# A change to a kernel

A Trainium2 kernel in Tile. Each change is traced through the code before it is run; then its result is given, and at the end why.

## The inputs

From the reference program:

~~~python
kernel_name = 'mk_gnn_preln_d1_gnn_r8_49c34e'
_drawn_inputs = setup_inputs
def setup_inputs(seed: int=0):
    np.random.seed(seed)
    _w = jnp.asarray
    def _rec_inputs():
        import jax
        import jax.numpy as jnp
        _gk = jax.random.key(seed)
        x = -0.000202 + 1 * jax.random.normal(jax.random.fold_in(_gk, 1), (12500, 128), jnp.float32)
        _s = jax.random.randint(jax.random.fold_in(_gk, 2), (200000,), 0, 12500, jnp.int32)
        _d = jax.random.randint(jax.random.fold_in(_gk, 3), (200000,), 0, 12500, jnp.int32)
        _loop = jnp.arange(12500, dtype=jnp.int32)
        src = jnp.concatenate([_s, _d, _loop])
        dst = jnp.concatenate([_d, _s, _loop])
        _o = jnp.argsort(dst, stable=True)
        src = src[_o]
        dst = dst[_o]
        edge_attr_64 = 0.000155561 + 1.00019 * jax.random.normal(jax.random.fold_in(_gk, 11), (412500, 64), jnp.float32)
        return (x, src, dst, edge_attr_64)
    x, src, dst, edge_attr_64 = _rec_inputs()
    def _L0_gnn_setup():
        import jax, jax.numpy as jnp
        import numpy as np
        N_NODES, N_EDGES = (6250, 75000)
        NODE_DIM, EDGE_DIM = (128, 64)
        H, HD = (4, 32)
        key = jax.random.key(seed)
        k = jax.random.split(key, 6)
        node_features = jax.random.normal(k[0], (N_NODES, NODE_DIM), jnp.float32)
        edge_indices = jax.random.randint(k[1], (2, N_EDGES), 0, N_NODES, jnp.int32)
        edge_features = jax.random.normal(k[2], (N_EDGES, EDGE_DIM), jnp.float32)
        W_node = jax.random.normal(k[3], (H * HD, NODE_DIM), jnp.float32) / np.sqrt(NODE_DIM).astype(np.float32)
        W_edge = jax.random.normal(k[4], (H * HD, EDGE_DIM), jnp.float32) / np.sqrt(EDGE_DIM).astype(np.float32)
        a = jax.random.normal(k[5], (H, 3 * HD), jnp.float32)
        return {'node_features': node_features, 'edge_indices': edge_indices, 'edge_features': edge_features, 'W_node': W_node, 'W_edge': W_edge, 'a': a}
    _L0_gnn_all = _L0_gnn_setup()
    _L0_gnn_in = {k: v for k, v in _L0_gnn_all.items() if k in ('W_node', 'W_edge', 'a')}
    del _L0_gnn_all
    return {'x': x, 'src': src, 'dst': dst, 'edge_attr_64': edge_attr_64, 'L0_gnn_W_node': _L0_gnn_in['W_node'], 'L0_gnn_W_edge': _L0_gnn_in['W_edge'], 'L0_gnn_a': _L0_gnn_in['a']}
def setup_inputs(seed=0):
    import zlib
    import numpy as np
    out = dict(_drawn_inputs(seed))
    spreads = {}
    factors = {}
    for name, (base, spread) in spreads.items():
        noise = np.random.default_rng([zlib.crc32(name.encode()), seed]).standard_normal(out[name].shape)
        drawn = base * np.exp(spread * noise) if base else spread * noise
        out[name] = jnp.asarray(drawn.astype(out[name].dtype))
    for name, factor in factors.items():
        out[name] = (out[name] * factor).astype(out[name].dtype)
    return out
~~~

## The kernel

This version passes the check below. Parts that the changes do not touch are left out, as marked.

~~~python
import itertools
from contextlib import ExitStack
import concourse.bass as bass
import concourse.tile as tile
from concourse import mybir
from concourse.bass import ds
from concourse.masks import make_identity
from concourse._compat import with_exitstack
F32 = mybir.dt.float32
BF16 = mybir.dt.bfloat16
I32 = mybir.dt.int32
AF = mybir.ActivationFunctionType
OP = mybir.AluOpType
AX = mybir.AxisListType
ENG = mybir.EngineType
P = 128
N = 12500
D = 128
E = 412500
K = 64
H = 4
HD = D // H
T = 7
CE = T * P
CT = 2 * T
NCH = -(-E // CE)
LAST = -(-(E - (NCH - 1) * CE) // P)
SB = 4
CB = 2 * SB
NBT = -(-NCH // CB)
NSC = NBT * SB
NC2 = NSC * 2
COLS = NSC * CT
HALF = 4 * P
MB = 2
MC = MB * CB
W = 32
NB = -(-N // P)
NQ = NB * (P // W)
GB = 7
XB = 9
XS = 3
FH = 2 * H
HB = HD + 1
ROW = FH + H * HB
R = CB * H
NQT = P // R
STOPS = (0, 18, 37)
AW = HD + 3
BUF = max(CE, MC * 2 * AW, CB * H * AW)
BANKS = 2
BIG = 2.0**100
EPS = 1e-5
def tiles_of(sc):
    return [T if c < NCH - 1 else max(LAST, 4) for c in (2 * sc, 2 * sc + 1) if c < NCH]
def filled(sc):
    return [T if c < NCH - 1 else LAST for c in (2 * sc, 2 * sc + 1) if c < NCH]
def parts():
    got, b0 = [], 0
    for n in [GB] * 13 + [3, NB - 13 * GB - 3]:
        last = (b0 + n) * P + 2 * W
        b = next((b for b in range(MB - 1, NBT, MB) if (b + 1) * CB * CE * N >= last * E), NBT - 1)
        got.append((b0, n, b if b0 + n < NB else NBT - 1))
        b0 += n
    return got
def groups_of(n):
    if n <= 4:
        return [(0, n, 0)]
    return [(0, 4, 0), (n - 4, 4, n - 4)]
@with_exitstack
def kernel_body(
# ... lines 72 to 82 left out
):
    nc = tc.nc
    NG = -(-NC2 // P)
    const = ctx.enter_context(tc.tile_pool(name="const", bufs=1))
    dram = ctx.enter_context(tc.tile_pool(name="dram", bufs=1, space=bass.MemoryType.DRAM))
    table = dram.tile([NB * P, ROW], F32, name="table")
    pens = dram.tile([NC2, CE + 1], F32, name="pens")
    ident = const.tile([P, P], F32, name="ident")
    make_identity(nc, ident)
    rsame = const.tile([P, W], F32, name="rsame")
    tsel = const.tile([P, P // W], F32, name="tsel")
    riota = const.tile([P, W], F32, name="riota")
    nc.gpsimd.iota(riota, pattern=[[1, W]], base=0, channel_multiplier=0,
                   allow_small_or_imprecise_dtypes=True)
    eps = const.tile([P, 1], F32, name="eps")
    nc.vector.memset(eps, EPS)
    rcol = const.tile([P, 1], F32, name="rcol")
    floor = const.tile([P, NC2], F32, name="floor")
    acc = const.tile([P, NQ, AW], F32, name="acc")
    lastm = const.tile([P, NC2, 2], F32, name="lastm")
    new = const.tile([P, NC2], F32, name="new")
    nid = const.tile([P, NC2 // 4], F32, name="nid")
    q0 = const.tile([1, NC2], I32, name="q0")
    least_i = const.tile([1, NC2], I32, name="least_i")
    wa3 = const.tile([P, SB, R], F32, name="wa3")
    tn = const.tile([P, NB, H], F32, name="tn")
    ext = const.tile([P, NG, 2], F32, name="ext")
    base = const.tile([1, NC2], F32, name="base")
    bad = const.tile([1, NC2], F32, name="bad")
    left_row = const.tile([1, NSC], F32, name="left_row")
    down = const.tile([1, NSC], F32, name="down")
    nc.gpsimd.iota(down, pattern=[[-1, NSC]], base=NSC, channel_multiplier=0,
                   allow_small_or_imprecise_dtypes=True)
    total = const.tile([1, 1], I32, name="total")
    twb = const.tile([P, 2, 2, R], F32, name="twb")
    nc.gpsimd.memset(twb, 0.0)
    gate = const.tile([P, 1], F32, name="gate")
    rhs_bufs = []
    for i in range(3):
        r = const.tile([P, T, H, AW], F32, name=f"rhs{i}")
        nc.gpsimd.memset(r[:, :, :, HD + 1:], 1.0)
        rhs_bufs.append(r)
    carry_m = const.tile([P, 1], F32, name="carry_m")
    nc.gpsimd.memset(carry_m, 0.0)
    carry = const.tile([P, AW - 1], F32, name="carry")
    nc.gpsimd.memset(carry, 0.0)
    indices = ctx.enter_context(tc.tile_pool(name="indices", bufs=3))
    def index(b):
        got = []
        for what, name in ((src, "src"), (dst, "dst")):
            t = indices.tile([P, SB * CT], I32, name=name)
            nc.sync.dma_start(t, what[:, b * SB * CT:(b + 1) * SB * CT])
            got.append(t)
        return got
    with (
        tc.manual_schedule(),
        tc.tile_pool(name="prep1", bufs=1) as p1,
        tc.tile_pool(name="prep2", bufs=2) as p2,
        tc.tile_pool(name="prep_ps", bufs=2, space=bass.MemoryType.PSUM) as pps,
    ):
        wn = p1.tile([P, D], F32, name="wn")
        nc.scalar.dma_start(wn, w_node)
        we = p1.tile([P, 2, K], F32, name="we")
        for s in range(2):
            nc.scalar.dma_start(we[:, s, :], w_edge)
        ac = p1.tile([P, 3], F32, name="ac")
        nc.scalar.dma_start(ac, a_col)
        dchs = []
        for g in range(NG):
            n = min(P, NC2 - g * P)
            dch = p1.tile([P, CE], I32, name=f"dch{g}")
            nc.scalar.dma_start(dch[:n, :], dstc[g * P:g * P + n, :])
            dchs.append(dch)
        pid = p1.tile([P, 1], I32, name="pid")
        nc.gpsimd.iota(pid, pattern=[[0, 1]], base=0, channel_multiplier=1)
        pr = p1.tile([P, 2], I32, name="pr")
        nc.vector.tensor_scalar(pr[:, 0:1], pid, W - 1, None, op0=OP.bitwise_and)
        nc.vector.tensor_scalar(pr[:, 1:2], pid, 5, None, op0=OP.arith_shift_right)
        prf = p1.tile([P, 2], F32, name="prf")
# ... lines 162 to 164 left out
        nc.vector.tensor_scalar(rsame, riota, rcol, None, op0=OP.is_equal)
        a_diag = p1.tile([P, 3, H], F32, name="a_diag")
        nc.vector.tensor_tensor(a_diag, ac[:, :, None].to_broadcast([P, 3, H]),
                                tsel[:, None, :].to_broadcast([P, 3, H]), op=OP.mult)
        wall = p1.tile([P, ROW], F32, name="wall")
        pw = pps.tile([P, D], F32, name="pw", bufs=1)
# ... lines 171 to 174 left out
        pa = pps.tile([P, FH], F32, name="pw", bufs=1)
        nc.tensor.matmul(pa, wn, a_diag[:, 0:2, :].rearrange("p j h -> p (j h)"), start=True, stop=True)
        nc.vector.tensor_copy(wall[:, :FH], pa)
        pe = pps.tile([P, H], F32, name="pw", bufs=1)
# ... lines 179 to 185 left out
        def extent(g):
            n = min(P, NC2 - g * P)
            dch = dchs[g]
            rise = p2.tile([P, CE - 1], I32, name="rise", bufs=NG)
            nc.gpsimd.tensor_tensor(rise[:n, :], dch[:n, 1:], dch[:n, :CE - 1], op=OP.subtract)
            pen = p2.tile([P, CE + 1], F32, name="pen", bufs=NG)
# ... lines 192 to 203 left out
        def load_rows(b0):
            n = min(XB, NB - b0)
            full = min(n, (N - b0 * P) // P)
            xg = p2.tile([P, XB, D], F32, name="xg", bufs=4)
            nc.sync.dma_start(xg[:, :full, :],
                              x[b0 * P:(b0 + full) * P, :].rearrange("(b p) d -> p b d", p=P))
            if full < n:
                nc.vector.memset(xg[:, full, :], 0.0)
                rest = N - (b0 + full) * P
                nc.sync.dma_start(xg[:rest, full, :], x[(b0 + full) * P:N, :])
            return b0, n, xg
        def split(b0, n, xg):
            rows = p2.tile([P, XB, ROW], F32, name="rows")
            for i0 in range(0, n, XS):
                u = Rows()
                u.b0, u.m = b0 + i0, min(XS, n - i0)
                u.x, u.rows = xg[:, i0:i0 + u.m, :], rows[:, i0:i0 + u.m, :]
                u.last = (b0, n, rows) if i0 + u.m == n else None
                yield u
        def all_rows():
            starts = list(range(0, NB, XB))
            loads = [load_rows(b0) for b0 in starts[:3]]
            for i in range(len(starts)):
                yield from split(*loads[i])
                if i + 3 < len(starts):
                    loads.append(load_rows(starts[i + 3]))
        def measure(u):
            u.mv = p2.tile([P, XS, 2], F32, name="mv", bufs=4)
            for i in range(u.m):
                stats = p2.tile([P, 6], F32, name="stats")
                nc.vector.bn_stats(stats, u.x[:, i, :])
                nc.vector.bn_aggr(u.mv[:, i, :], stats)
        def deviate(u):
            u.rstd = p2.tile([P, XS], F32, name="rstd", bufs=4)
            nc.scalar.activation(u.rstd[:, :u.m], u.mv[:, :u.m, 1], AF.Sqrt, bias=eps)
            nc.vector.reciprocal(u.rstd[:, :u.m], u.rstd[:, :u.m])
            u.shift = p2.tile([P, XS], F32, name="shift", bufs=4)
            nc.vector.scalar_tensor_tensor(u.shift[:, :u.m], u.mv[:, :u.m, 0], -1.0, u.rstd[:, :u.m],
                                           op0=OP.mult, op1=OP.mult)
        def normalize(u):
            u.hn = p2.tile([P, XS, D], F32, name="hn", bufs=3)
            for i in range(u.m):
                nc.scalar.activation(u.hn[:, i, :], u.x[:, i, :], AF.Relu, scale=u.rstd[:, i:i + 1],
                                     bias=u.shift[:, i:i + 1])
        def turn(u):
            pt = pps.tile([P, XS, P], F32, name="pt")
            for i in range(u.m):
                nc.tensor.transpose(pt[:, i, :], u.hn[:, i, :], ident)
            u.hT = p2.tile([P, XS, P], F32, name="hT", bufs=3)
            nc.vector.tensor_copy(u.hT[:, :u.m, :], pt[:, :u.m, :])
        def project(u):
            u.ph = pps.tile([P, XS, ROW], F32, name="ph")
            for i in range(u.m):
                nc.tensor.matmul(u.ph[:, i, :], u.hT[:, i, :], wall, start=True, stop=True)
        def keep_rows(u):
            nc.scalar.copy(u.rows, u.ph[:, :u.m, :])
            nc.vector.memset(u.rows[:, :, FH:].rearrange("p b (h k) -> p b h k", h=H)[:, :, :, HD], 1.0)
            nc.vector.tensor_copy(tn[:, u.b0:u.b0 + u.m, :], u.ph[:, :u.m, H:FH])
            if u.last:
                b0, n, rows = u.last
                nc.scalar.dma_start(table[b0 * P:(b0 + n) * P, :].rearrange("(b p) c -> p b c", p=P),
                                    rows[:, :n, :])
# ... lines 266 to 296 left out
        pb = [pps.tile([P, NC2], F32, name=f"pb{k}", bufs=1) for k in range(2)]
# ... lines 298 to 302 left out
        low = p1.tile([P, NC2], F32, name="low")
        nc.vector.tensor_copy(low, pb[0])
        top = p1.tile([P, NC2], F32, name="top")
        nc.vector.tensor_tensor_scan(top, low, low, 0.0, op0=OP.max, op1=OP.max)
        off = p1.tile([P, NC2], F32, name="off")
# ... lines 308 to 312 left out
        bi = p1.tile([P, NC2], I32, name="bi")
        nc.vector.tensor_copy(bi, top)
        nc.vector.tensor_copy(least_i, bi[0:1, :])
        bl = p1.tile([P, NC2], I32, name="bl")
        nc.vector.tensor_scalar(bl, bi, 5, None, op0=OP.arith_shift_right)
        nc.vector.tensor_copy(q0, bl[0:1, :])
        qn = p1.tile([P, NC2], F32, name="qn")
        nc.vector.tensor_copy(qn, bl)
        bm = p1.tile([P, NC2], F32, name="bm")
        nc.vector.tensor_scalar(bl, bi, W - 1, None, op0=OP.bitwise_and)
        nc.vector.tensor_copy(bm, bl)
        later = p1.tile([P, NC2], F32, name="later")
# ... lines 325 to 328 left out
        last = p1.tile([P, NC2], F32, name="last")
        nc.vector.memset(last, 1.0)
        nc.vector.tensor_copy(last[:, :NCH - 1], new[:, 1:NCH])
        nc.vector.tensor_scalar(new[:, 1:], new[:, 1:], -BIG, None, op0=OP.mult)
        nc.vector.tensor_tensor(lastm[:, :, 1], last, later, op=OP.mult)
        nc.vector.tensor_tensor(lastm[:, :, 0], last, lastm[:, :, 1], op=OP.subtract)
        for a in range(4):
            r = slice(a * W, (a + 1) * W)
            nc.vector.tensor_scalar(nid[r, :], top[r, :].rearrange("p (b a) -> p b a", a=4)[:, :, a], rcol[r, :],
                                    None, op0=OP.add)
    stack = ctx.enter_context(ExitStack())
    work = stack.enter_context(tc.tile_pool(name="work", bufs=1))
    ps = stack.enter_context(tc.tile_pool(name="ps", bufs=1, space=bass.MemoryType.PSUM))
    bank = ps.tile([P, 2 * T * R + W + GB * 4], F32, name="exr")
    exr = [bank[:, k * T * R:(k + 1) * T * R].rearrange("p (t r) -> p t r", t=T) for k in range(2)]
    rows_ps = bank[:, 2 * T * R:2 * T * R + W]
    em_ps = bank[:, 2 * T * R + W:]
    nc.scalar.copy(rows_ps, riota)
    class Batch:
        pass
    def load(s):
        c0 = s.b * CB
        s.eft = work.tile([P, SB, CE], F32, name="eft")
        nc.sync.dma_start(s.eft, ef[s.b * SB:(s.b + 1) * SB, :, :].rearrange("j p e -> p j e"))
        s.mem = work.tile([P, 2, CE], F32, name="mem")
        for k in range(2):
            rows = dstc[c0 + 4 * k:c0 + 4 * k + 4, :]
            nc.sync.dma_start(s.mem[:, k, :].bitcast(I32), rows[:, None, :].to_broadcast([4, W, CE]))
        _, at = nc.values_load_multi_w_load_instructions(
            least_i[0:1, c0:c0 + CB], engines=[ENG.SP], min_val=0, max_val=NB * P - W,
            skip_runtime_bounds_check_because="a dst is at most N, and N + W at most NB * P")
        for i, v in enumerate(at):
            r = (i % 4) * W
            nc.sync.dma_start(twb[r:r + W, s.b % 2, i // 4, i * H:(i + 1) * H], table[ds(v, W), H:FH])
        s.hs = work.tile([P, SB * CT, ROW], F32, name="hs", bufs=2)
        s.tiles = []
        for t in range(T):
            for sc in range(s.b * SB, (s.b + 1) * SB):
                held = filled(sc) + [0, 0]
                for c in range(2):
                    i = (sc - s.b * SB) * CT + c * T + t
                    if t < held[c]:
                        s.tiles.append(i)
                    else:
                        nc.vector.memset(s.hs[:, i, :], 0.0)
    def gather(s, stop, sums=None):
        if sums is not None:
            nc.gpsimd.tensor_copy(gate, sums)
        i0 = STOPS[stop]
        i1 = STOPS[stop + 1] if stop + 1 < len(STOPS) else len(s.tiles)
        for i in s.tiles[i0:i1]:
            nc.gpsimd.indirect_dma_start(
                out=s.hs[:, i, :], out_offset=None, in_=table[:, :],
                in_offset=bass.IndirectOffsetOnAxis(ap=s.src[:, i:i + 1], axis=0))
    def load_pen(s):
        s.pen = work.tile([R, CE + 1], F32, name="pen")
        rows = pens[s.b * CB:(s.b + 1) * CB, :]
        nc.sync.dma_start(s.pen, rows[:, None, :].to_broadcast([CB, H, CE + 1]))
    def begin(s):
        for k in range(2):
            pair = 2 * s.b + k
            nc.vector.tensor_scalar(s.mem[:, k, :], s.mem[:, k, :].bitcast(I32), nid[:, pair:pair + 1], None,
                                    op0=OP.is_equal)
        s.z = ps.tile([R, CE], F32, name="z")
        for part in (slice(0, HALF), slice(HALF, CE)):
            for j in range(SB):
                nc.tensor.matmul(s.z[:, part], wa3[:, j, :], s.eft[:, j, part], start=(j == 0), stop=False)
        for part in (slice(0, HALF), slice(HALF, CE)):
            for k in range(2):
                nc.tensor.matmul(s.z[:, part], twb[:, s.b % 2, k, :], s.mem[:, k, part], start=False,
                                 stop=(k == 1))
        dk = work.tile([P, SB * CT], I32, name="dk")
        nc.vector.tensor_scalar(dk, s.dst, W - 1, None, op0=OP.bitwise_and)
        key = work.tile([P, SB * CT], F32, name="key")
        nc.vector.tensor_tensor(key.rearrange("p (c t) -> p c t", t=T), s.dst.rearrange("p (c t) -> p c t", t=T),
                                floor[:, s.b * CB:(s.b + 1) * CB, None].to_broadcast([P, CB, T]), op=OP.subtract)
        nc.vector.tensor_scalar(key, key, float(W), float(W), op0=OP.is_ge, op1=OP.mult)
        nc.vector.tensor_tensor(key, key, dk, op=OP.add)
        s.hot = []
        for j in range(SB):
            sc = s.b * SB + j
            if not tiles_of(sc):
                continue
            hot = work.tile([P, CT, W], F32, name="hot", bufs=4)
            nc.vector.tensor_tensor(hot, rows_ps[:, None, :].to_broadcast([P, CT, W]),
                                    key[:, j * CT:(j + 1) * CT, None].to_broadcast([P, CT, W]),
                                    op=OP.is_equal)
            s.hot.append(hot)
    def weigh(s):
        zst = work.tile([P, T, R], F32, name="zst")
        nc.vector.transpose(zst.rearrange("p t i -> p (t i)"),
                            s.hs.rearrange("p (q t) k -> p t q k", t=T)[:, :, :, :H])
        att = work.tile([P, BUF], F32, name="a")[:R, :CE]
        def grouped(what, g):
            return what.rearrange("r (t g i) -> r g t i", g=NQT, i=R)[:, g, :, :]
        for g in range(NQT):
            nc.vector.tensor_tensor(grouped(s.z, g), grouped(s.z, g), zst[g * R:(g + 1) * R, :, :], op=OP.add)
            nc.scalar.activation(grouped(att, g), grouped(s.z, g), AF.Identity, scale=0.2)
        nc.vector.tensor_tensor(s.z, s.z, att, op=OP.max)
        up = ps.tile([P, BANKS * 512], F32, name="up")[:R, :CE]
        nc.vector.tensor_tensor_scan(up, s.pen[:, :CE], s.z, 0.0, op0=OP.add, op1=OP.max)
        m = work.tile([P, BUF], F32, name="m")[:R, :CE]
        nc.vector.tensor_tensor_scan(m[:, ::-1], s.pen[:, CE:0:-1], up[:, ::-1], 0.0, op0=OP.add, op1=OP.max)
        nc.vector.tensor_tensor(att, s.z, m, op=OP.subtract)
        both = work.tile([P, 2, T, R], F32, name="both")
# ... lines 434 to 437 left out
                                           grouped(m, g), op0=OP.mult, op1=OP.mult)
        s.ex, s.mx = exr
        for k, what in enumerate(exr):
            nc.vector.transpose(what.rearrange("p t r -> p (t r)"),
                                both[:, k, :, :].rearrange("p t r -> p (t r)"))
    def scatter(s, follow):
        out = []
        for j in range(SB):
            sc = s.b * SB + j
            tiles = tiles_of(sc)
            if not tiles:
                continue
            pa = ps.tile([P, 2, H * AW], F32, name="pa", bufs=2)
            out.append((j, len(tiles), pa))
            for c, n in enumerate(tiles):
                q = 2 * j + c
                rhs = rhs_bufs[(2 * sc + c) % 3]
                nc.scalar.copy(rhs[:, :n, :, HD + 2], s.mx[:, :n, q * H:(q + 1) * H])
                i0 = j * CT + c * T
                nc.vector.tensor_tensor(
                    rhs[:, :n, :, :HB], s.hs[:, i0:i0 + n, FH:].rearrange("p t (h d) -> p t h d", h=H),
                    s.ex[:, :n, q * H:(q + 1) * H, None].to_broadcast([P, n, H, HB]), op=OP.mult)
                for i in range(n):
                    g = i % 4
                    nc.tensor.matmul(pa[g * W:(g + 1) * W, c, :], s.hot[j][:, c * T + i, :],
                                     rhs[:, i, :, :].rearrange("p h k -> p (h k)"),
                                     start=(i < 4), stop=(i + 4 >= n), tile_position=(0, g * W))
                if c == 0 and len(out) > 1:
                    keep(s, *out[-2])
                    follow(out[-2][0])
        keep(s, *out[-1])
    def keep(s, j, n, pa):
        nc.scalar.copy(s.pas[:, 2 * j:2 * j + n, :], pa[:, :n, :])
    merged = {}
    def collect(s):
        n = s.chunks
        t2 = ps.tile([P, CB, AW], F32, name="t2")
        for h in range(H):
            nc.tensor.matmul(t2[h * W:(h + 1) * W, :n, :], rsame, s.pas[:, :n, h * AW:(h + 1) * AW],
                             start=True, stop=True, tile_position=(0, h * W))
        k = s.b % MB
        if k == 0:
            merged["r"] = work.tile([P, AW, MC + 1], F32, name="r")
        at = 1 + k * CB
        nc.scalar.copy(merged["r"][:, :, at:at + n], t2[:, :n, :].rearrange("p c d -> p d c"))
    def merge(g, n):
        c0 = g * MC
        r = merged["r"]
        f = ps.tile([P, BANKS * 512], F32, name="up")[:, :(AW - 1) * (MC + 1)].rearrange("p (d c) -> p d c", d=AW - 1)
        nc.vector.memset(f[:, :, 0], 0.0)
        m = r[:, AW - 1, 1:n + 1]
        run = work.tile([P, MC + 1], F32, name="run")
        nc.vector.tensor_copy(run[:, 0:1], carry_m)
        mc = work.tile([P, MC], F32, name="mc")
        nc.vector.tensor_scalar(mc[:, :n], m, 0.0, None, op0=OP.max)
        nc.vector.tensor_tensor_scan(run[:, 1:n + 1], new[:, c0:c0 + n], mc[:, :n], run[:, 0:1],
                                     op0=OP.add, op1=OP.max)
        nc.vector.tensor_copy(carry_m, run[:, n:n + 1])
        dif = work.tile([P, 2, MC], F32, name="dif")
        nc.vector.tensor_tensor(dif[:, 0, :n], run[:, 0:n], run[:, 1:n + 1], op=OP.subtract)
        nc.vector.tensor_tensor(dif[:, 0, :n], dif[:, 0, :n], new[:, c0:c0 + n], op=OP.add)
        nc.vector.tensor_tensor(dif[:, 1, :n], m, run[:, 1:n + 1], op=OP.subtract)
        nc.scalar.activation(f[:, :HD + 1, 1:n + 1], dif[:, 0, None, :n].to_broadcast([P, HD + 1, n]), AF.Exp)
        scale = work.tile([P, MC], F32, name="scale")
        nc.scalar.activation(scale[:, :n], dif[:, 1, :n], AF.Exp)
        nc.vector.tensor_scalar(f[:, HD + 1, 1:n + 1], new[:, c0:c0 + n], 1.0 / BIG, 1.0, op0=OP.mult, op1=OP.add)
        nc.vector.tensor_copy(r[:, :AW - 1, 0], carry)
        part = r[:, :HD + 1, 1:n + 1]
        nc.vector.tensor_tensor(part, part, scale[:, None, :n].to_broadcast([P, HD + 1, n]), op=OP.mult)
        val = work.tile([P, CE], F32, name="up")[:, :(AW - 1) * (MC + 1)]
        val = val.rearrange("p (d c) -> p d c", d=AW - 1)
        if n < MC:
            nc.vector.memset(f[:, :, n + 1:], 0.0)
            nc.vector.memset(r[:, :, n + 1:], 0.0)
        nc.vector.tensor_tensor_scan(val.rearrange("p d c -> p (d c)"), f.rearrange("p d c -> p (d c)"),
                                     r[:, :AW - 1, :].rearrange("p d c -> p (d c)"), 0.0,
                                     op0=OP.mult, op1=OP.add)
        nc.vector.tensor_copy(carry, val[:, :, n])
        put = work.tile([P, BUF], F32, name="a")[:, :MC * 2 * AW].rearrange("p (c j d) -> p c j d", c=MC, j=2)
        here = ps.tile([P, MC, 2], F32, name="t2")[:, :n, :]
        nc.vector.tensor_copy(here, lastm[:, c0:c0 + n, :])
        nc.vector.tensor_tensor(put[:, :n, :, AW - 1], here, run[:, 1:n + 1, None].to_broadcast([P, n, 2]),
                                op=OP.mult)
        for k in range(2):
            nc.vector.tensor_tensor(put[:, :n, k, :AW - 1], val[:, :, 1:n + 1].rearrange("p d c -> p c d"),
                                    here[:, :, k:k + 1].to_broadcast([P, n, AW - 1]), op=OP.mult)
        for i0 in range(0, n, CB):
            k = min(CB, n - i0)
            _, got = nc.values_load_multi_w_load_instructions(
                q0[0:1, c0 + i0:c0 + i0 + k], engines=[ENG.DVE], min_val=0, max_val=NQ - 2,
                skip_runtime_bounds_check_because="a dst is at most N, so its column is at most N // W")
            for i, v in enumerate(got):
                cols = acc[:, ds(v, 2), :]
                nc.vector.tensor_tensor(cols, cols, put[:, i0 + i, :, :], op=OP.add)
    def count_windows():
        nc.vector.memset(ext[:, :, 1], 0.0)
        for g in range(NG):
            n = min(P, NC2 - g * P)
            dch = work.tile([P, CE], I32, name="up")
            nc.sync.dma_start(dch[:n, :], dstc[g * P:g * P + n, :])
            nc.vector.tensor_reduce(ext[:n, g, 1:2], dch[:n, :], AX.X, OP.max)
        far = work.tile([P, NG], I32, name="far")
        nc.vector.tensor_tensor(far, ext[:, :, 1], ext[:, :, 0], op=OP.subtract)
        nc.vector.tensor_scalar(far, far, 5, None, op0=OP.arith_shift_right)
        more = work.tile([P, NG], F32, name="more")
        nc.vector.tensor_copy(more, far)
        row = ps.tile([1, NC2], F32, name="t2")
        for g in range(NG):
            n = min(P, NC2 - g * P)
            nc.tensor.matmul(row[:, g * P:g * P + n], more[:n, g:g + 1], ident[:n, :n], start=True, stop=True)
        both = work.tile([1, NC2], F32, name="both")
        nc.vector.tensor_tensor(both, row, bad, op=OP.add)
        by_step = both.rearrange("p (s c) -> p s c", c=2)
        nc.vector.tensor_tensor(left_row, by_step[:, :, 0], by_step[:, :, 1], op=OP.max)
        sum_f = work.tile([1, 1], F32, name="sum_f")
        nc.vector.tensor_reduce(sum_f, left_row, AX.X, OP.add)
        need = work.tile([P, CE], F32, name="up")[0:1, :NC2]
        nc.vector.memset(need, 0.0)
        for b0, n, b in parts():
            c = (b + 1) * CB
            if c < NCH:
                nc.vector.memset(need[:, c:c + 1], float((b0 + n) * (P // W)))
        nc.vector.tensor_tensor(both, q0, need, op=OP.is_lt)
        more_f = work.tile([1, 1], F32, name="more_f")
        nc.vector.tensor_reduce(more_f, both, AX.X, OP.add)
        nc.vector.tensor_scalar(more_f, more_f, 1.0, None, op0=OP.min)
        nc.vector.tensor_tensor(total, more_f, sum_f, op=OP.max)
    def finish(pool, psum, tag, bufs, em, b0, n):
        q = slice(b0 * 4, (b0 + n) * 4)
        full = min(n, (N - b0 * P) // P)
        left = N - (b0 + full) * P
        xg = pool.tile([P, GB, D], F32, name="xg")
        nc.sync.dma_start(xg[:, :full, :], x[b0 * P:(b0 + full) * P, :].rearrange("(b p) d -> p b d", p=P))
        if full < n:
            nc.vector.memset(xg[:, full, :], 0.0)
            nc.sync.dma_start(xg[:left, full, :], x[(b0 + full) * P:N, :])
        em = em[:, :n * 4]
        nc.scalar.activation(em, acc[:, q, AW - 1], AF.Exp, scale=-1.0)
        rest = pool.tile([P, GB * 4], F32, name="rest")[:, :n * 4]
        nc.vector.tensor_scalar(rest, acc[:, q, HD + 1], -1.0, float(E), op0=OP.mult, op1=OP.add)
        nc.vector.tensor_tensor(em, em, rest, op=OP.mult)
        nc.vector.tensor_tensor(em, em, acc[:, q, HD], op=OP.add)
        nc.vector.reciprocal(em, em)
        wgt = pool.tile([P, BUF], F32, name="a")[:, :GB * 4 * HD].rearrange("p (q d) -> p q d", d=HD)
        nc.vector.tensor_tensor(wgt[:, :n * 4, :], acc[:, q, :HD], em[:, :, None].to_broadcast([P, n * 4, HD]),
                                op=OP.mult)
        w4 = wgt.rearrange("p (b s) d -> p b s d", s=4)
        for h in range(H):
            po = psum.tile([P, GB, HD], F32, name=tag, bufs=bufs)
            for s in range(4):
                nc.tensor.matmul(po[s * W:(s + 1) * W, :n, :], ident[h * W:(h + 1) * W, h * W:(h + 1) * W],
                                 w4[h * W:(h + 1) * W, :n, s, :], start=True, stop=True,
                                 tile_position=(h * W, s * W))
            cols = slice(h * HD, (h + 1) * HD)
            nc.vector.tensor_tensor(xg[:, :n, cols], po[:, :n, :], xg[:, :n, cols], op=OP.add)
        def store():
            nc.sync.dma_start(out[b0 * P:(b0 + full) * P, :].rearrange("(b p) d -> p b d", p=P), xg[:, :full, :])
            if full < n:
                nc.sync.dma_start(out[(b0 + full) * P:N, :], xg[:left, full, :])
        return store
    batches = {}
    def batch(b):
        if b not in batches:
            s = batches[b] = Batch()
            s.b = b
            s.chunks = min(CB, NCH - b * CB)
        return batches[b]
    stores = []
    with tc.manual_schedule():
        for b in range(-1, NBT):
            if b == -1:
                for k in range(2):
                    batch(k).src, batch(k).dst = early[k]
                load_pen(batch(0))
            elif b + 2 < NBT:
                batch(b + 2).src, batch(b + 2).dst = index(b + 2)
            if b + 1 < NBT:
                load(batch(b + 1))
                if b >= 1:
                    at = 1 + (b - 1) % MB * CB
                    gather(batch(b + 1), 0, merged["r"][:, 0, at:at + 1])
                else:
                    for k in range(len(STOPS) if b < 0 else 1):
                        gather(batch(b + 1), k)
            if b >= 0:
                s = batch(b)
                weigh(s)
                if b + 1 < NBT:
                    load_pen(batch(b + 1))
                for store in stores:
                    store()
                stores.clear()
                s.pas = work.tile([P, BUF], F32, name="m")[:, :CB * H * AW].rearrange("p (c k) -> p c k", c=CB)
                def follow(j):
                    if b + 1 < NBT and j in (0, 2):
                        gather(batch(b + 1), 1 + j // 2, s.pas[:, 2 * j, 0:1])
                scatter(s, follow)
            if b + 1 < NBT:
                begin(batch(b + 1))
            if b >= 0:
                collect(batch(b))
                if (b + 1) % MB == 0 or b == NBT - 1:
                    g = b // MB
                    merge(g, min(MC, NCH - g * MC))
                del batches[b]
            if b == 3:
                count_windows()
            for b0, n, last in parts():
                if last == b:
                    stores.append(finish(work, ps, "pa", 2, em_ps, b0, n))
        for store in stores:
            store()
    stack.close()
    stack = ctx.enter_context(ExitStack())
    work = stack.enter_context(tc.tile_pool(name="rest", bufs=1))
    ps = stack.enter_context(tc.tile_pool(name="rest_ps", bufs=1, space=bass.MemoryType.PSUM))
    def window():
        neg_big = work.tile([P, 1], F32, name="neg_big")
        nc.vector.memset(neg_big, -BIG)
        ones = work.tile([1, P], F32, name="ones")
        nc.vector.memset(ones, 1.0)
        rsum = work.tile([P, P // W, W], F32, name="rsum")
        nc.vector.tensor_copy(rsum, rsame[:, None, :].to_broadcast([P, P // W, W]))
        tq = work.tile([P, NQ], F32, name="tq")
        for s in range(P // W):
            ptn = ps.tile([P, NB], F32, name="pz")
            for h in range(H):
                nc.tensor.matmul(ptn[h * W:(h + 1) * W, :], ident[s * W:(s + 1) * W, s * W:(s + 1) * W],
                                 tn[s * W:(s + 1) * W, :, h], start=True, stop=True,
                                 tile_position=(s * W, h * W))
            nc.vector.tensor_copy(tq.rearrange("p (b s) -> p b s", s=P // W)[:, :, s], ptn)
        hit = work.tile([1, NSC], F32, name="hit")
        nc.vector.scalar_tensor_tensor(hit, left_row, 0.0, down, op0=OP.is_gt, op1=OP.mult)
        first = work.tile([1, 1], F32, name="first")
        nc.vector.tensor_reduce(first, hit, AX.X, OP.max)
        sel = work.tile([1, NSC], F32, name="sel")
        nc.vector.tensor_scalar(sel, down, first, None, op0=OP.is_equal)
        got = work.tile([1, 3], F32, name="got")
        rows = [base.rearrange("p (s c) -> p s c", c=2)[:, :, c] for c in range(2)]
        for i, row in enumerate([left_row] + rows):
            nc.vector.tensor_tensor(hit, sel, row, op=OP.mult)
            nc.vector.tensor_reduce(got[:, i:i + 1], hit, AX.X, OP.add)
        nc.vector.tensor_tensor(left_row, left_row, sel, op=OP.subtract)
        start = work.tile([1, 2], F32, name="start")
        nc.vector.scalar_tensor_tensor(start, got[:, 0:1].to_broadcast([1, 2]), float(W), got[:, 1:3],
                                       op0=OP.mult, op1=OP.add)
        none = work.tile([1, 1], F32, name="none")
        nc.vector.tensor_scalar(none, first, 0.0, 1e6, op0=OP.is_equal, op1=OP.mult)
        nc.vector.tensor_scalar(start, start, none, None, op0=OP.add)
        vals = work.tile([1, 3], I32, name="vals")
        nc.vector.tensor_scalar(first, first, -1.0, float(NSC), op0=OP.mult, op1=OP.add)
        nc.vector.tensor_scalar(vals[:, 0:1], first, float(NSC - 1), None, op0=OP.min)
        low = work.tile([1, 2], F32, name="low")
        nc.vector.tensor_scalar(low, start, float(W * (NQ - 2)), 0.0, op0=OP.min, op1=OP.max)
        nc.vector.tensor_copy(vals[:, 1:3], low)
        nc.vector.tensor_scalar(vals[:, 1:3], vals[:, 1:3], 5, None, op0=OP.arith_shift_right)
        sc = nc.values_load(vals[0:1, 0:1], engines=[ENG.SP], min_val=0, max_val=NSC - 1)
        q = [nc.values_load(vals[0:1, 1 + c:2 + c], engines=[ENG.DVE], min_val=0, max_val=NQ - 2)
             for c in range(2)]
        eft = work.tile([P, CE], F32, name="eft")
        nc.sync.dma_start(eft, ef[ds(sc, 1), :, :].rearrange("o p e -> p (o e)"))
        src_w = work.tile([P, CT], I32, name="src_w")
        nc.sync.dma_start(src_w, src.rearrange("p (s t) -> p s t", t=CT)[:, ds(sc, 1), :])
        dw = work.tile([P, CT], I32, name="dst_w")
        nc.sync.dma_start(dw, dst.rearrange("p (s t) -> p s t", t=CT)[:, ds(sc, 1), :])
        hs = work.tile([P, CT, ROW], F32, name="hs")
# ... lines 704 to 707 left out
        pst = ps.tile([P, 2], F32, name="pz")
        nc.tensor.matmul(pst, ones, start, start=True, stop=True)
        stc = work.tile([P, 2], F32, name="stc")
        nc.vector.tensor_copy(stc, pst)
        rel = work.tile([P, 2, T], F32, name="rel")
        nc.vector.tensor_tensor(rel, dw.rearrange("p (c t) -> p c t", c=2),
                                stc[:, :, None].to_broadcast([P, 2, T]), op=OP.subtract)
        far = work.tile([P, 2, T], F32, name="far")
        nc.vector.tensor_scalar(far, rel, float(W), float(W), op0=OP.is_ge, op1=OP.mult)
        nc.vector.tensor_scalar(rel, rel, 0.0, float(W), op0=OP.is_lt, op1=OP.mult)
        nc.vector.tensor_tensor(far, far, rel, op=OP.add)
        nc.vector.tensor_scalar(dw, dw, W - 1, None, op0=OP.bitwise_and)
        key_w = work.tile([P, CT], F32, name="key_w")
        nc.vector.tensor_tensor(key_w, far.rearrange("p c t -> p (c t)"), dw, op=OP.add)
        sti = work.tile([P, 2], I32, name="sti")
        nc.vector.tensor_copy(sti, stc)
        nc.vector.tensor_scalar(sti, sti, W - 1, None, op0=OP.bitwise_and)
        rem = work.tile([P, 2], F32, name="rem")
        nc.vector.tensor_copy(rem, sti)
        mask = work.tile([P, 2, 2], F32, name="mask")
        nc.vector.tensor_scalar(mask[:, :, 0], rem, rcol, None, op0=OP.is_le)
        nc.vector.tensor_scalar(mask[:, :, 1], rem, rcol, None, op0=OP.is_gt)
        hmask = work.tile([P, 2, H, 2], F32, name="hmask")
        nc.vector.tensor_tensor(hmask, mask[:, :, None, :].to_broadcast([P, 2, H, 2]),
                                tsel[:, None, :, None].to_broadcast([P, 2, H, 2]), op=OP.mult)
        hot = work.tile([P, CT, W], F32, name="hot")
        nc.vector.tensor_tensor(hot, riota[:, None, :].to_broadcast([P, CT, W]),
                                key_w[:, :, None].to_broadcast([P, CT, W]), op=OP.is_equal)
        pen = work.tile([P, CT, W], F32, name="pen")
        nc.scalar.activation(pen, hot, AF.Identity, scale=BIG, bias=neg_big)
        pz = ps.tile([P, CE], F32, name="pz2")
        for part in (slice(0, HALF), slice(HALF, CE)):
            nc.tensor.matmul(pz[:W, part], wa3[:, 0, :], eft[:, part], start=True, stop=True)
        ze = work.tile([W, CE], F32, name="ze")
        nc.vector.tensor_copy(ze, pz[:W, :])
        pzt = ps.tile([P, T, W], F32, name="pz")
        for t in range(T):
            nc.tensor.transpose(pzt[:, t, :], ze[:, t * P:(t + 1) * P], ident[:W, :W])
        z = work.tile([P, CT, H], F32, name="z")
# ... lines 747 to 750 left out
        pt = ps.tile([P, 4, P], F32, name="pt")
# ... lines 752 to 754 left out
        hot_t = work.tile([P, 4, P], F32, name="hot_t")
        nc.scalar.copy(hot_t, pt)
        fade = work.tile([P, 2, 2], F32, name="fade")
        d = work.tile([P, 2, 2, H, 2], F32, name="d")
        for c in range(2):
            g = work.tile([P, T, H, W], F32, name="g")
# ... lines 761 to 763 left out
            pg = ps.tile([P, T * P], F32, name="pg")
            for i in range(T):
                nc.tensor.transpose(pg[:, i * P:(i + 1) * P], g[:, i, :, :].rearrange("p h r -> p (h r)"), ident)
            zmax = work.tile([P, 1], F32, name="zmax")
# ... lines 768 to 770 left out
            u = work.tile([P, 2], F32, name="u")
            nc.vector.scalar_tensor_tensor(u, tt, zmax, mask[:, c, :], op0=OP.add, op1=OP.mult)
            tm = work.tile([P, 2, 2], F32, name="tm")
# ... lines 774 to 780 left out
        dr = work.tile([P, 2, 2 * H], F32, name="dr")
        nc.vector.tensor_reduce(dr, d.rearrange("p c k h j -> p c (k h) j"), AX.X, OP.add)
        pe = ps.tile([P, CT + 2, 2 * H], F32, name="pe")
# ... lines 784 to 786 left out
        bd = work.tile([P, 2, 4, 2 * H], F32, name="bd")
        nc.vector.tensor_tensor(bd, ptm[:, :, None, :].to_broadcast([P, 2, 4, 2 * H]),
                                tsel[:, None, :, None].to_broadcast([P, 2, 4, 2 * H]), op=OP.mult)
        for i, (c, f, w, u) in enumerate(groups):
            end = groups[i + 1][1] if i + 1 < len(groups) and groups[i + 1][0] == c else T
            nc.tensor.matmul(pe[:, c * T + f:c * T + end, :].rearrange("p t k -> p (t k)"),
                             hot_t[:w * W, i, :], bd[:w * W, c, :end - f, :].rearrange("p t k -> p (t k)"),
                             start=True, stop=True)
        att = work.tile([P, CT, H], F32, name="att")
        nc.vector.tensor_tensor(att, pe[:, :CT, :H], z, op=OP.add)
        nc.vector.scalar_tensor_tensor(att, att, 0.2, att, op0=OP.mult, op1=OP.max)
        nc.vector.tensor_tensor(att, att, pe[:, :CT, H:], op=OP.subtract)
        nc.vector.tensor_scalar(att, att, 0.0, None, op0=OP.min)
        for c in range(2):
            nc.scalar.activation(rhs_bufs[c][:, :, :, HD], att[:, c * T:(c + 1) * T, :], AF.Exp)
        pa = ps.tile([P, 2, H * AW], F32, name="pa")
        pas = work.tile([P, 2, H * AW], F32, name="pas")
        t2 = ps.tile([P, 2, AW], F32, name="pt")
        for c in range(2):
            t = slice(c * T, (c + 1) * T)
            rhs = rhs_bufs[c]
            nc.vector.tensor_tensor(rhs[:, :, :, :HD],
                                    hs[:, t, FH:].rearrange("p t (h d) -> p t h d", h=H)[:, :, :, :HD],
                                    rhs[:, :, :, HD:HD + 1].to_broadcast([P, T, H, HD]), op=OP.mult)
            for i in range(T):
                k = i % 4
                nc.tensor.matmul(pa[k * W:(k + 1) * W, c, :], hot[:, c * T + i, :],
                                 rhs[:, i, :, :].rearrange("p h k -> p (h k)"),
                                 start=(i < 4), stop=(i + 4 >= T), tile_position=(0, k * W))
        nc.scalar.copy(pas, pa)
        for h in range(H):
            nc.tensor.matmul(t2[h * W:(h + 1) * W, :, :], rsame, pas[:, :, h * AW:(h + 1) * AW],
                             start=True, stop=True, tile_position=(0, h * W))
        for c in range(2):
            cols = acc[:, ds(q[c], 2), :AW - 1]
            t3 = work.tile([P, 2, AW - 1], F32, name="t3")
            nc.vector.tensor_tensor(t3, t2[:, c, None, :AW - 1].to_broadcast([P, 2, AW - 1]),
                                    mask[:, c, :, None].to_broadcast([P, 2, AW - 1]), op=OP.mult)
            old = cols[:, :, :HD + 1]
            nc.vector.tensor_tensor(old, old, fade[:, c, :, None].to_broadcast([P, 2, HD + 1]), op=OP.mult)
            nc.vector.tensor_tensor(cols, cols, t3, op=OP.add)
        rest = work.tile([1, 1], F32, name="left")
        nc.vector.tensor_reduce(rest, left_row, AX.X, OP.max)
        done = work.tile([1, 1], I32, name="done")
        nc.vector.tensor_scalar(done, rest, 0.0, None, op0=OP.is_le)
        rounds = nc.values_load(done[0:1, 0:1], min_val=0, max_val=1)
        with tc.For_i(0, rounds, 1):
            for b0 in range(0, NB, GB):
                finish(work, ps, "pt", 1, ps.tile([P, GB * 4], F32, name="pz"), b0, min(GB, NB - b0))()
    windows = nc.values_load(total[0:1, 0:1], min_val=0, max_val=NCH * NQ)
    with tc.For_i(0, windows, 1):
        window()
def kernel(x, src, dst, edge_attr_64, L0_gnn_W_node, L0_gnn_W_edge, L0_gnn_a):
    import numpy as np
    import concourse.bacc as bacc
    from concourse.bass_utils import run_bass_kernel_spmd
    def padded(v, fill):
        full = np.full((NC2 * CE,) + v.shape[1:], fill, v.dtype)
        full[:E] = v
        return full
    s = padded(np.asarray(src), 0).reshape(COLS, P)
    d = padded(np.asarray(dst), N)
    f = padded(np.asarray(edge_attr_64), 0).reshape(NSC, 2, CE, K).transpose(0, 1, 3, 2)
    arrays = {
# ... lines 851 to 857 left out
        "a_col": np.ascontiguousarray(
            np.asarray(L0_gnn_a).reshape(H, 3, HD).transpose(0, 2, 1)).reshape(D, 3),
    }
    nc = bacc.Bacc("TRN2", target_bir_lowering=False, num_devices=1)
    args = [nc.dram_tensor(f"in_{k}", v.shape, mybir.dt.from_np(v.dtype), kind="ExternalInput").ap()
            for k, v in arrays.items()]
    args.append(nc.dram_tensor("out_0", (N, D), F32, kind="ExternalOutput").ap())
    with tile.TileContext(nc) as tc:
        kernel_body(tc, *args)
    r = run_bass_kernel_spmd(nc, [{f"in_{k}": v for k, v in arrays.items()}], core_ids=[0])
    return r.results[0]["out_0"]
~~~

## The check

Each version is built for the chip and then run in the instruction-level simulator with its race detector on. The run must end, and the outputs must be finite and agree with the reference within bounds. A version can fail by a data race, a semaphore race, a deadlock, NaN or inf, wrong values, a read of memory that it has not written, or a refusal by the build. The simulator fills memory that was never written with NaN and refuses most reads of bytes that still belong to an earlier tile. Tile gives a tile its slot at its first write; tiles of one tag take their slots in the order in which the code first writes them, while other ready work may be reordered; a deadlock over slots is found when the kernel is built.

## Change 1, to the kernel above

~~~diff
--- before.py
+++ after.py
@@ -31,6 +31,7 @@
 NSC = NBT * SB
 NC2 = NSC * 2
 COLS = NSC * CT
+G = 3
 HALF = 4 * P
 MB = 2
 MC = MB * CB
@@ -52,7 +53,7 @@
 BIG = 2.0**100
 EPS = 1e-5
 def tiles_of(sc):
-    return [T if c < NCH - 1 else max(LAST, 4) for c in (2 * sc, 2 * sc + 1) if c < NCH]
+    return [T if c < NCH - 1 else max(LAST, G) for c in (2 * sc, 2 * sc + 1) if c < NCH]
 def filled(sc):
     return [T if c < NCH - 1 else LAST for c in (2 * sc, 2 * sc + 1) if c < NCH]
 def parts():
@@ -373,7 +374,7 @@
                         nc.vector.memset(s.hs[:, i, :], 0.0)
     def gather(s, stop, sums=None):
         if sums is not None:
-            nc.gpsimd.tensor_copy(gate, sums)
+            nc.gpsimd.tensor_copy(gate[:sums.shape[0], :], sums)
         i0 = STOPS[stop]
         i1 = STOPS[stop + 1] if stop + 1 < len(STOPS) else len(s.tiles)
         for i in s.tiles[i0:i1]:
@@ -441,15 +442,10 @@
             nc.vector.transpose(what.rearrange("p t r -> p (t r)"),
                                 both[:, k, :, :].rearrange("p t r -> p (t r)"))
     def scatter(s, follow):
-        out = []
+        last = None
         for j in range(SB):
             sc = s.b * SB + j
-            tiles = tiles_of(sc)
-            if not tiles:
-                continue
-            pa = ps.tile([P, 2, H * AW], F32, name="pa", bufs=2)
-            out.append((j, len(tiles), pa))
-            for c, n in enumerate(tiles):
+            for c, n in enumerate(tiles_of(sc)):
                 q = 2 * j + c
                 rhs = rhs_bufs[(2 * sc + c) % 3]
                 nc.scalar.copy(rhs[:, :n, :, HD + 2], s.mx[:, :n, q * H:(q + 1) * H])
@@ -457,23 +453,30 @@
                 nc.vector.tensor_tensor(
                     rhs[:, :n, :, :HB], s.hs[:, i0:i0 + n, FH:].rearrange("p t (h d) -> p t h d", h=H),
                     s.ex[:, :n, q * H:(q + 1) * H, None].to_broadcast([P, n, H, HB]), op=OP.mult)
-                for i in range(n):
-                    g = i % 4
-                    nc.tensor.matmul(pa[g * W:(g + 1) * W, c, :], s.hot[j][:, c * T + i, :],
-                                     rhs[:, i, :, :].rearrange("p h k -> p (h k)"),
-                                     start=(i < 4), stop=(i + 4 >= n), tile_position=(0, g * W))
-                if c == 0 and len(out) > 1:
-                    keep(s, *out[-2])
-                    follow(out[-2][0])
-        keep(s, *out[-1])
-    def keep(s, j, n, pa):
-        nc.scalar.copy(s.pas[:, 2 * j:2 * j + n, :], pa[:, :n, :])
+                pa = ps.tile([P, G * H * AW], F32, name="pa", bufs=2)
+                order = [*range(0, n - G, G), n - G] if n % G == 0 else [0, n - n % G, *range(G, n - n % G, G)]
+                for i in order:
+                    w = min(G, n - i)
+                    nc.tensor.matmul(pa[:w * W, :w * H * AW],
+                                     s.hot[j][:, c * T + i:c * T + i + w, :].rearrange("p t r -> p (t r)"),
+                                     rhs[:, i:i + w, :, :].rearrange("p t h k -> p (t h k)"),
+                                     start=(i == order[0]), stop=(i == order[-1]))
+                if last is not None:
+                    keep(s, *last)
+                    if last[0] % 2:
+                        follow(last[0] // 2)
+                last = (q, pa)
+        keep(s, *last)
+    def keep(s, q, pa):
+        for g in range(G):
+            rows = slice(g * W, (g + 1) * W)
+            nc.scalar.copy(s.pas[rows, q, :], pa[rows, g * H * AW:(g + 1) * H * AW])
     merged = {}
     def collect(s):
         n = s.chunks
         t2 = ps.tile([P, CB, AW], F32, name="t2")
         for h in range(H):
-            nc.tensor.matmul(t2[h * W:(h + 1) * W, :n, :], rsame, s.pas[:, :n, h * AW:(h + 1) * AW],
+            nc.tensor.matmul(t2[h * W:(h + 1) * W, :n, :], rsame[:G * W, :], s.pas[:G * W, :n, h * AW:(h + 1) * AW],
                              start=True, stop=True, tile_position=(0, h * W))
         k = s.b % MB
         if k == 0:
@@ -562,7 +565,7 @@
         nc.vector.tensor_reduce(more_f, both, AX.X, OP.add)
         nc.vector.tensor_scalar(more_f, more_f, 1.0, None, op0=OP.min)
         nc.vector.tensor_tensor(total, more_f, sum_f, op=OP.max)
-    def finish(pool, psum, tag, bufs, em, b0, n):
+    def finish(pool, psum, tag, em, b0, n):
         q = slice(b0 * 4, (b0 + n) * 4)
         full = min(n, (N - b0 * P) // P)
         left = N - (b0 + full) * P
@@ -582,14 +585,16 @@
         nc.vector.tensor_tensor(wgt[:, :n * 4, :], acc[:, q, :HD], em[:, :, None].to_broadcast([P, n * 4, HD]),
                                 op=OP.mult)
         w4 = wgt.rearrange("p (b s) d -> p b s d", s=4)
+        po = psum.tile([P, 2, 512], F32, name=tag)[:, :, :2 * GB * HD].rearrange("p k (h b d) -> p k h b d", h=2, d=HD)
         for h in range(H):
-            po = psum.tile([P, GB, HD], F32, name=tag, bufs=bufs)
             for s in range(4):
-                nc.tensor.matmul(po[s * W:(s + 1) * W, :n, :], ident[h * W:(h + 1) * W, h * W:(h + 1) * W],
+                nc.tensor.matmul(po[s * W:(s + 1) * W, h // 2, h % 2, :n, :],
+                                 ident[h * W:(h + 1) * W, h * W:(h + 1) * W],
                                  w4[h * W:(h + 1) * W, :n, s, :], start=True, stop=True,
                                  tile_position=(h * W, s * W))
-            cols = slice(h * HD, (h + 1) * HD)
-            nc.vector.tensor_tensor(xg[:, :n, cols], po[:, :n, :], xg[:, :n, cols], op=OP.add)
+        for k in range(2):
+            cols = xg[:, :n, k * 2 * HD:(k + 1) * 2 * HD].rearrange("p b (h d) -> p h b d", d=HD)
+            nc.vector.tensor_tensor(cols, po[:, k, :, :n, :], cols, op=OP.add)
         def store():
             nc.sync.dma_start(out[b0 * P:(b0 + full) * P, :].rearrange("(b p) d -> p b d", p=P), xg[:, :full, :])
             if full < n:
@@ -630,7 +635,7 @@
                 s.pas = work.tile([P, BUF], F32, name="m")[:, :CB * H * AW].rearrange("p (c k) -> p c k", c=CB)
                 def follow(j):
                     if b + 1 < NBT and j in (0, 2):
-                        gather(batch(b + 1), 1 + j // 2, s.pas[:, 2 * j, 0:1])
+                        gather(batch(b + 1), 1 + j // 2, s.pas[:G * W, 2 * j + 1, 0:1])
                 scatter(s, follow)
             if b + 1 < NBT:
                 begin(batch(b + 1))
@@ -644,7 +649,7 @@
                 count_windows()
             for b0, n, last in parts():
                 if last == b:
-                    stores.append(finish(work, ps, "pa", 2, em_ps, b0, n))
+                    stores.append(finish(work, ps, "up", em_ps, b0, n))
         for store in stores:
             store()
     stack.close()
@@ -832,7 +837,7 @@
         rounds = nc.values_load(done[0:1, 0:1], min_val=0, max_val=1)
         with tc.For_i(0, rounds, 1):
             for b0 in range(0, NB, GB):
-                finish(work, ps, "pt", 1, ps.tile([P, GB * 4], F32, name="pz"), b0, min(GB, NB - b0))()
+                finish(work, ps, "pg", ps.tile([P, GB * 4], F32, name="pz"), b0, min(GB, NB - b0))()
     windows = nc.values_load(total[0:1, 0:1], min_val=0, max_val=NCH * NQ)
     with tc.For_i(0, windows, 1):
         window()
~~~

### Trace

1. The diff, hunk by hunk.
- `G = 3`, and `tiles_of` pads the last chunk to `max(LAST, G)`.
- `gather`: the copy into `gate` is cut to `sums.shape[0]` partitions.
- `scatter`: one `pa` tile per chunk, shape `[P, G*H*AW]`, tag "pa", bufs=2. Matmuls take up to three edge tiles at once, in `order`.
- `keep`: three ScalarE copies of diagonal blocks into `s.pas`.
- `collect`: contraction over 96 partitions.
- `finish`: one `po` of `[P, 2, 512]` for all four heads, two adds in place of four.
- `follow`: reads `s.pas[:96, 2*j+1, 0:1]`.
- The `finish` callers pass tags "up" and "pg" in place of "pa" and "pt".

2. Constants. CE = 896. NCH = ceil(412500/896) = 461, since 460·896 = 412160. LAST = ceil(340/128) = 3, so the last chunk has n = 3. AW = 35, H·AW = 140, G·H·AW = 420 fp32 = 1680 bytes, inside one 2 KiB bank. NBT = 58. The last batch has `chunks` = 461 − 456 = 5: sc = 228 and 229 give [7, 7], sc = 230 gives [3], sc = 231 gives [].

3. `order`. For n = 7, 7 % 3 = 1, so the list is [0, 6, *range(3, 6, 3)] = [0, 6, 3], with w = 3, 1, 3. Tiles 0–2, 6 and 3–5 are each covered once. For n = 3, range(0, 0, 3) is empty and the list is [0], one matmul with start and stop both set.

4. Does the accumulation in `pa` mix or lose terms? The matmul at i = 0 has start=True and writes `pa[:96, :420]`, three quadrants. It clears their bits and sets them on columns 0–419. At i = 6 it writes `pa[:32, :140]` without start and adds tile 6 onto diagonal block 0. At i = 3 it adds over all of 96 × 420. Block g (rows 32g.., columns 140g..) then holds hot[g]ᵀ·rhs[g] + hot[3+g]ᵀ·rhs[3+g], plus tile 6 in block 0. The off-diagonal blocks hold cross terms, and `keep` copies only `pa[rows, g*H*AW:(g+1)*H*AW]`. The widest matmul comes first, so every byte that `keep` reads has been overwritten.

5. Operands of those matmuls. `s.hot[j][:, a:a+w, :]` is contiguous over (t r), 96 or 32 columns. `rhs[:, i:i+w]` is contiguous over (t h k), at most 420 columns. For n = 3 only `rhs[:, :3]` is read. Columns :HB and HD+2 are written in that trip, and column HD+1 by the opening memset `r[:, :, :, HD + 1:]`. `filled` also gives 3 tiles for that chunk, so all of them are gathered.

6. Slots of "pa". Chunk q writes its tile, and then `keep(s, *last)` reads the tile of chunk q−1. Chunk q+1 needs the slot of q−1, whose reader has been issued already. The final `keep` frees the last tile of the batch. `finish` no longer draws on this tag. Two slots suffice.

7. `s.pas` rows 96–127 are no longer written. Does anything read them under that name? `collect` reads `s.pas[:G*W, :n, ...]` against `rsame[:G*W, :]`, both starting at partition 0. `rsame[p, r]` compares `riota` with `rcol`; the line that writes `rcol` is left out. In the last batch q runs 0–4 and `s.chunks` = 5, so columns :5 are all written. `follow` runs after `keep` of odd q: q = 1 gives follow(0), which reads column 1, and q = 5 gives follow(2), which reads column 5. Each was just written on rows 0–95. `gate[:96]` matches in shape, and both operands are SBUF, which GpSimd may touch. The other caller passes 128 partitions of `merged["r"]`.

8. PSUM space in the main pool. "exr" is 448 + 32 + 28 = 508 fp32, one bank. "z" is 896 fp32, two banks. "up" is 1024 fp32, two banks. "pa" takes two banks and "t2" one. The total is 8, and `po` at 2·512 fp32 equals the existing size of "up". In the rest pool `pg` was 896 fp32, padded to two banks, and `po` needs two banks.

9. Slot order of "up", bufs=1. In trip b `weigh` writes `up` and its reader, the reverse scan into `m`, follows. `merge` then writes `f`, read last by the scan into `val`. `finish` then writes `po`, read by the two adds. The next `weigh` comes after those adds in the code. Each tile's readers precede the next tile's first write, so there is no cycle. In `window`, the `pg` tiles are consumed before the inner `For_i`.

10. Layout of `po`. Each bank k holds 2·7·32 = 448 fp32, with h % 2 selecting an offset of 0 or 224. Head 0 goes to bank 0, columns 0–223. Head 1 goes to bank 0, columns 224–447. Heads 2 and 3 go to bank 1 in the same way. Every matmul has start=True, and clearing bits leaves data alone, so head 1 does not erase head 0's values. The adds pair `po[:, k, :, :n, :]` (p h b d) with `xg` columns 64k..64k+63 rearranged to p h b d, one PSUM input each. The arithmetic is right.

11. Are those matmuls ordered against each other? `tile_position=(h * W, s * W)` makes h the row tile. The sequence for the first part (b0 = 0, n = 7) is:
- (row 0, s = 0..3) into bank 0, quadrants 0–3;
- then at once (row 32, s = 0..3) into bank 0, quadrants 0–3;
- rows 64 and 96 likewise into bank 1.

The matmul (h = 1, s = 0) writes bank 0, quadrant 0, which (h = 0, s = 0) wrote four instructions earlier from another row tile. The Trainium skill, "PSUM — Partial Sum Buffer", states that different row tiles cannot use one bank at the same time, that software must synchronise them, and that two such writes of one tiling mode into one bank and quadrant raise the collision error. The Trainium skill, "TensorE: Matmul & The Clock Gate", states that matmuls on distinct row tiles run concurrently, starting about 4 ns apart, so in-order start and end does not keep them apart. Each of these moves 224 columns.

12. What separated the heads before the change? Each head had its own `po` tile. With bufs=2, heads 0 and 1 were live tiles in different banks. Head 2 waited for the slot that the VectorE add of head 0 released. With bufs=1 in `window`, every head waited on the preceding add. The change moves both adds after all sixteen matmuls and removes those waits. All sixteen depend on `wgt`, `ident` and the slot of `po`, and two TensorE writes within one tile get queue order only. No printed line puts a semaphore between head 0 and head 1.

13. Weighing. Steps 3 to 10 close: sums, shapes, first writes, slots and space all hold. Step 11 stays open: two row tiles write one bank and quadrant with nothing between them. The loop over `parts()` calls `finish` in the main loop on every input, so the first call meets this whatever the schedule of the other engines. No earlier fault was found. The remaining doubt is whether the conflict is caught already at build time. The forecast is a PSUM bank conflict between the head-0 and head-1 matmuls into `po`.

Verdict before the run: it fails with a data race (chance of passing: 17 in 100).

### Result

The version failed with a data race.

~~~text
PsumBankConflict: PSUM bank conflict (core 0): PE WRITE(up_3947) and the earlier PE WRITE(up_3947) both use PSUM bank 3, partitions 0-31, and nothing orders them: the earlier instruction is PE instruction #464 and engine PE is only synchronized with PE instructions through #463. PSUM collision: two Tensor Engine matmuls from different row tiles (stationary operands at SBUF partitions 0 and 32, tiling mode 32x32) write the same PSUM bank quadrant (partitions 0-31 and 0-31) without ordering. The PE array runs different row tiles of one tiling mode concurrently; on trn2 this is NRT error 1004 (PSUM_COLLISION) at 4 or more fp32 columns per matmul and silently wrong sums at 1-2 columns.
Prior Instruction I-3948 :  PE Matmult wait:S[DVE_49]>=764 out=[dt.float32@up_3947_set:[[1024, 32], [1, 224]]] in=[dt.float32@a_3945_set:[[1120, 32], [128, 7], [1, 32]], dt.float32@ident_62_set:[[128, 32], [1, 32]]] start_tensor_calc=True stop_tensor_calc=True tile_size=(32, 32) tile_position=(0, 0) 
Current Instruction I-3952 :  PE Matmult out=[dt.float32@up_3947_set+224:[[1024, 32], [1, 224]]] in=[dt.float32@a_3945_set+35840:[[1120, 32], [128, 7], [1, 32]], dt.float32@ident_62_set+4128:[[128, 32], [1, 32]]] start_tensor_calc=True stop_tensor_calc=True tile_size=(32, 32) tile_position=(32, 0) 
~~~

## Trying a fix

Step 11 of the trace found this: the message's I-3948 is head 0, tile_position (0, 0), and I-3952 is head 1, tile_position (32, 0), at up_3947 offset 224. Both write PSUM bank 3, partitions 0-31; step 12 names the waits that the change removed.

~~~diff
--- before.py
+++ after.py
@@ -586,14 +586,14 @@
                                 op=OP.mult)
         w4 = wgt.rearrange("p (b s) d -> p b s d", s=4)
-        po = psum.tile([P, 2, 512], F32, name=tag)[:, :, :2 * GB * HD].rearrange("p k (h b d) -> p k h b d", h=2, d=HD)
-        for h in range(H):
-            for s in range(4):
-                nc.tensor.matmul(po[s * W:(s + 1) * W, h // 2, h % 2, :n, :],
-                                 ident[h * W:(h + 1) * W, h * W:(h + 1) * W],
-                                 w4[h * W:(h + 1) * W, :n, s, :], start=True, stop=True,
-                                 tile_position=(h * W, s * W))
         for k in range(2):
+            po = psum.tile([P, 2, 512], F32, name=tag)[:, :, :GB * HD].rearrange("p h (b d) -> p h b d", d=HD)
+            for h in range(2 * k, 2 * k + 2):
+                for s in range(4):
+                    nc.tensor.matmul(po[s * W:(s + 1) * W, h % 2, :n, :],
+                                     ident[h * W:(h + 1) * W, h * W:(h + 1) * W],
+                                     w4[h * W:(h + 1) * W, :n, s, :], start=True, stop=True,
+                                     tile_position=(h * W, s * W))
             cols = xg[:, :n, k * 2 * HD:(k + 1) * 2 * HD].rearrange("p b (h d) -> p h b d", d=HD)
-            nc.vector.tensor_tensor(cols, po[:, k, :, :n, :], cols, op=OP.add)
+            nc.vector.tensor_tensor(cols, po[:, :, :n, :], cols, op=OP.add)
         def store():
             nc.sync.dma_start(out[b0 * P:(b0 + full) * P, :].rearrange("(b p) d -> p b d", p=P), xg[:, :full, :])
~~~

Each pair of heads now fills two banks, one row tile per bank. The second pair takes the same one-slot tag, so its first matmul waits for the add that read the first pair. That orders heads 0 and 2, and 1 and 3, in both callers. Two adds, both tags and the eight banks stay as they were. The remaining risk is a fault later in the run, past the point where the first run stopped; a pass is expected. Chance of passing: 90 in 100.

The patched version passed the check.

The pass confirms that splitting `po` by head pair removes the reported conflict; the patched version was not run on a chip. The patch cures the fault: the two heads of a pair write different banks, and the next pair waits for the add. It gives up the single `po` for all heads, so heads 2 and 3 cannot overlap the first add. The two adds remain. The printed result does not show whether the "pg" caller ran at all, since the trip count `windows` is known only at run time.

## Why change 1 failed

The deciding rule stands in the message and in the Trainium skill, "PSUM — Partial Sum Buffer", which agree: different row tiles of one tiling mode may not write one bank and quadrant at once, and software must order them.

What protected these lines before was one `po` per head, with slot reuse waiting on a VectorE add. A chip would likely meet the same conflict (not run): the skill reports error 1004 from 4 fp32 columns up.

The trace in hindsight. The forecast was right. Step 11 decided it, and step 12 gave the waits that the change removed. Step 11's "bank 0" is the tile's first bank. Step 7 rested on the left-out line that writes `rcol` and said so. The result settles the doubt of step 13: the kernel built, and the conflict was reported as a race. The patched version keeps the change outside the `po` block of `finish`, so its pass supports steps 3 to 8 in the simulator. It replaces the layout of step 10 and gives "up" two tiles per `finish` where step 9 counted one.

To carry over. When a change merges several PSUM tiles into one, or moves their readers behind all the matmuls, list for each bank and quadrant the row tiles that write it. Two different row tiles of one tiling mode on one bank and quadrant need a wait or an explicit drain between them, since TensorE queue order does not keep them apart.
